# A change to a kernel

A Trainium2 kernel in raw Bass. Each change is traced through the code before it is run; then its result is given, and at the end why.

## The inputs

From the reference program:

~~~python
kernel_name = 'mk_cond_seq_d4_seqx_r2_7553a3'
~~~

The reference program's inputs, by name, type and shape:

~~~text
x: float32 [8, 512, 512]
cond_256: float32 [8, 128]
L0_cond_norm_w: float32 [512, 128]
L0_cond_up_w: float32 [4096, 512]
L0_cond_down_w: float32 [512, 2048]
L1_cond_Wd: float32 [128, 512]
L1_cond_bd: float32 [128]
L1_cond_Wu: float32 [512, 128]
L1_cond_bu: float32 [512]
L1_cond_Wdd: float32 [65536, 128]
L1_cond_bdd: float32 [65536]
L1_cond_Wdu: float32 [65536, 128]
L1_cond_bdu: float32 [65536]
L2_cond_weight: float32 [512]
L2_cond_bias: float32 [512]
L2_cond_lin_w: float32 [512, 128]
L2_cond_lin_b: float32 [512]
L3_cond_attn_gamma_w: float32 [512, 128]
L3_cond_attn_beta_w: float32 [512, 128]
L3_cond_W_q: float32 [512, 512]
L3_cond_W_k: float32 [512, 512]
L3_cond_W_v: float32 [512, 512]
L3_cond_W_o: float32 [512, 512]
L3_cond_attn_alpha_w: float32 [512, 128]
L3_cond_ffn_gamma_w: float32 [512, 128]
L3_cond_ffn_beta_w: float32 [512, 128]
L3_cond_gate_w: float32 [2048, 512]
L3_cond_hidden_w: float32 [2048, 512]
L3_cond_out_w: float32 [512, 2048]
L3_cond_out_b: float32 [512]
L3_cond_ffn_alpha_w: float32 [512, 128]
~~~

## The kernel

This version passes the check below. Parts that the changes do not touch are left out, as marked.

~~~python
from contextlib import ExitStack
import concourse.bass as bass
from concourse import mybir
F32 = mybir.dt.float32
F16 = mybir.dt.float16
BF16 = mybir.dt.bfloat16
ALU = mybir.AluOpType
ACT = mybir.ActivationFunctionType
AX = mybir.AxisListType
P = 128
NB, S, D = 8, 512, 512
C = D // P
FF = 2048
NJ = FF // P
NH, DH = 16, 32
# ... lines 16 to 18 left out
UP_PIECES = 8
DOWN_PIECES = 4
# ... lines 21 to 28 left out
UP_SCALE = 64.0
ACT_SCALE = 16.0
W_SCALE = 16.0
ROUND = 12582912.0
MAX_SCALE = 64.0
SCORE_SCALE = (NH / D) ** 0.5
G_SCALE = 16.0
# ... lines 36 to 44 stand in the diff
PV_LINB, PV_W, PV_B, PV_BU, PV_OUTB = range(5)
def layer0(nc, t, dram):
    with ExitStack() as ctx:
        def sb(name, shape, dt=F32):
            return ctx.enter_context(nc.sbuf_tensor(name, shape, dt))
        def sem(name):
            return ctx.enter_context(nc.semaphore(name))
        up_hi = sb("up_hi", [P, NJ, C, 2 * P], F16)
        up_lo = sb("up_lo", [P, NJ, C, 2 * P], F16)
        down_q = sb("down_q", [P, NJ, D], BF16)
# ... lines 55 to 73 left out
        base_b = sb("base_b", [P, 2, D])
# ... lines 75 to 79 left out
        ps_u = ctx.enter_context(nc.psum_tensor("ps_u", [P, 4, S], F32))
        ps_hy = ctx.enter_context(nc.psum_tensor("ps_hy", [P, 2, S], F32))
        ps_max = ctx.enter_context(nc.psum_tensor("ps_max", [P, S], F32))
# ... lines 83 to 115 left out
        scaled = sem("scaled")
# ... lines 117 to 125 left out
        with nc.Block() as block:
            @block.sync
            def _(sp):
# ... lines 129 to 131 left out
                for dst, src in ((t["ident"], "ident"), (t["pvec"], "pvec"), (t["bd"], "bd"),
                                 (t["base"], "base_w"), (base_b, "base_b")):
                    sp.dma_start(dst[:], dram[src]).then_inc(const_in, 16)
                for n in range(SETUP_PIECES):
# ... lines 136 to 138 left out
                    if n < UP_PIECES:
                        src = dram["up"][n]
                    else:
                        src = dram["down"][(n - UP_PIECES) % DOWN_PIECES]
# ... lines 143 to 204 left out
                    nc.tensor.matmul(ps_sq[:], t["ones"][:], sumsq[:], start=True, stop=True)\
# ... lines 206 to 222 left out
                nc.tensor.matmul(ps_max[:, 0:1], t["ones"][:], abs_tot[:], start=True, stop=True).then_inc(wsum, 1)
# ... lines 224 to 274 left out
            def _(act):
                def squares(n):
                    act.wait_ge(x_next_in, 16 * (n + 1))
                    for c in range(C):
                        if c < 2:
                            act.wait_ge(h0_ready, C * n)
                        else:
                            act.wait_ge(square_used, n * C + c - 1)
                        nc.scalar.activation(tmp[:, c % 2, :], x_next[:, c, :], ACT.Square).then_inc(square_done, 1)
# ... lines 284 to 287 left out
                def root(n):
                    act.wait_ge(sumsq_done, n + 1)
                    if n is not 0:
                        act.wait_ge(h0_ready, C * n)
                    nc.scalar.activation(rstd[:], ps_sq[:], ACT.Sqrt, bias=t["eps6"][:], scale=1.0 / D)\
                        .then_inc(sqrt_done, 1)
# ... lines 294 to 312 left out
                def batch(b, last):
                    for j in range(NJ):
# ... lines 315 to 319 left out
                        nc.scalar.activation(gelu[:, j % 2, :], ps_u[:, 2 * (j % 2) + 1, :], ACT.Gelu,
                                             scale=1.0 / (UP_SCALE * ACT_SCALE)).then_inc(gelu_done, 1)
# ... lines 322 to 342 left out
            def _(dve):
                def add_squares(n):
# ... lines 345 to 348 left out
                    for c in range(2, C):
                        dve.wait_ge(square_done, C * n + c + 1)
                        dve.wait_ge(square_used, C * n + c)
                        add = nc.vector.tensor_tensor(sumsq[:], sumsq[:], tmp[:, c % 2, :], ALU.add)
# ... lines 353 to 355 left out
                def normalise(n):
                    dve.wait_ge(sqrt_done, n + 1)
                    nc.vector.reciprocal(rstd[:], rstd[:]).then_inc(rstd_ready, 1)
                    dve.wait_ge(rstd_ready, n + 1)
                    dve.wait_ge(derived, 7)
                    for c in range(C + 1):
                        if c < C:
                            if c >= 2:
                                dve.wait_ge(h0_ready, C * n + c - 1)
                            nc.vector.scalar_tensor_tensor(out=tmp[:, c % 2, :], in0=x_next[:, c, :],
                                                           scalar=t["cn"][:, CN_NORM, c, bass.ds(n, 1)],
                                                           in1=rstd[:], op0=ALU.mult, op1=ALU.mult)\
                                .then_inc(hf_done, 1)
                        if c >= 1:
                            dve.wait_ge(hi_done, C * n + c)
                            nc.vector.tensor_tensor(h0_lo[:, c - 1, :], tmp[:, (c - 1) % 2, :],
                                                    h0_hi[:, c - 1, :], ALU.subtract).then_inc(h0_ready, 1)
# ... lines 373 to 406 left out
                nc.vector.tensor_reduce(abs_tot[:], abs_sum[:], AX.X, ALU.add).then_inc(wstep, 1)
# ... lines 408 to 411 left out
                nc.vector.tensor_scalar(w_mean127[:], w_mean[:], 1.0 / 127.0, None, ALU.mult).then_inc(wstep, 1)
                nc.vector.reciprocal(w_scale[:], w_mean[:]).then_inc(wstep, 1)
# ... lines 414 to 425 left out
                def batch(b, last):
                    for j in range(NJ):
                        dve.wait_ge(gelu_done, NJ * b + j + 1)
                        nc.vector.scalar_tensor_tensor(out=h[:, j, :], in0=ps_u[:, 2 * (j % 2), :],
                                                       scalar=1.0 / (UP_SCALE * ACT_SCALE), in1=gelu[:, j % 2, :],
                                                       op0=ALU.mult, op1=ALU.mult).then_inc(h_done, 1)
# ... lines 432 to 442 left out
                    nc.vector.reciprocal(inv_max[:], ps_max[:]).then_inc(max_read, 1)
                    nc.vector.tensor_copy(max_row[:], ps_max[:]).then_inc(max_read, 1)
                    dve.wait_ge(max_read, 4 * b + 3)
                    for g in range(5):
                        if g < 4:
                            part = h[:, 4 * g:4 * g + 4, :]
                            nc.vector.scalar_tensor_tensor(out=part, in0=part, scalar=127.0,
                                                           in1=inv_max[:].unsqueeze(1).broadcast_to((P, 4, S)),
                                                           op0=ALU.mult, op1=ALU.mult).then_inc(scaled, 1)
                        if g >= 1:
                            dve.wait_ge(scaled, 4 * b + g)
                            dve.wait_ge(q_ready, 4 * b + g - 1)
                            nc.vector.tensor_scalar(q[g - 1], h[:, 4 * g - 4:4 * g, :], ROUND, ROUND,
                                                    ALU.add, ALU.subtract).then_inc(q_ready, 1)
                    dve.wait_ge(q_ready, 4 * b + 4)
                    dve.sem_inc(max_read, 1)
                    if not last:
                        normalise(b + 1)
                    dve.wait_ge(x_res_in, 16 * b + 16)
                    for c in range(C):
# ... lines 463 to 465 left out
                        nc.vector.scalar_tensor_tensor(out=gelu[:, c % 2, :], in0=ps_u[:, c, :], scalar=w_mean127[:],
                                                       in1=max_row[:], op0=ALU.mult, op1=ALU.mult).then_inc(y_part, 1)
                        dve.wait_ge(y_part, C * b + c + 1)
                        nc.vector.tensor_tensor(x_res[:, c, :], gelu[:, c % 2, :], x_res[:, c, :], ALU.add)\
# ... lines 470 to 474 left out
def layers123(nc, t, dram):
    with ExitStack() as ctx:
        def sb(name, shape, dt=F32):
            return ctx.enter_context(nc.sbuf_tensor(name, shape, dt))
        def sem(name):
            return ctx.enter_context(nc.semaphore(name))
        w_hi = sb("w_hi", [P, 4, C, D], F16)
        w_lo = sb("w_lo", [P, 4, C, D], F16)
        xa = sb("xa", [P, C, S])
        xr = sb("xr", [P, C, S])
# ... lines 485 to 491 stand in the diff
        a_hi = sb("a_hi", [P, C, S], F16)
        a_lo = sb("a_lo", [P, C, S], F16)
        qs = sb("qs", [P, NH, S], F16)
        ks = sb("ks", [P, NH, S], F16)
        vs = sb("vs", [P, 4, NH, 3 * DH], F16)
        prob = sb("prob", [P, 2, 4, S])
        p_hi = sb("p_hi", [P, 2, 4, S], F16)
        p_lo = sb("p_lo", [P, 2, 4, S], F16)
        av = sb("av", [3 * DH, 2, 4, S])
        nrm = sb("nrm", [P, 2, 3, S])
# ... lines 502 to 505 left out
        halves = prob[:].rearrange("p a k s -> p (a k s)").bitcast(F16).rearrange("p (t c s) -> p t c s", t=4, c=C)
        ps_s = ctx.enter_context(nc.psum_tensor("ps_s", [P, 4, S], F32))
        ps_t = ctx.enter_context(nc.psum_tensor("ps_t", [P, 2, S], F32))
        ps_av = ctx.enter_context(nc.psum_tensor("ps_av", [P, S], F32))
        ps_m = ctx.enter_context(nc.psum_tensor("ps_m", [P, S], F32))
# ... lines 511 to 513 left out
        presets = sem("presets")
# ... lines 515 to 517 left out
        prep_mm = sem("prep_mm")
        m_free = sem("m_free")
        dn_done = sem("dn_done")
        x2_done = sem("x2_done")
        pair_done = sem("pair_done")
        total_ready = sem("total_ready")
        xc_done = sem("xc_done")
# ... lines 525 to 530 stand in the diff
        a_hi_done = sem("a_hi_done")
        a_done = sem("a_done")
        xr_copied = sem("xr_copied")
# ... lines 534 to 540 left out
        neg_ready = sem("neg_ready")
        row_mm = sem("row_mm")
# ... lines 543 to 555 stand in the diff
        x4_done = sem("x4_done")
        x4_stored = sem("x4_stored")
        STACKS = 2 * 4 * 3
        def m_use(b, k, last=False):
            return PREP_STEPS + (NH + PREP_STEPS) * b + PREP_SLOTS[k] + 1 + k
        def m_use_row(b, h, last):
            before = 0 if last else sum(s < h for s in PREP_SLOTS)
            return PREP_STEPS + (NH + PREP_STEPS) * b + h + before
        with nc.Block() as block:
            @block.sync
            def _(sp):
                sp.dma_start(xa[:], dram["y"][0]).then_inc(x1_in, 16)
# ... lines 568 to 570 left out
                def stack(n):
                    for part, dst, base in ((0, qs, 0), (1, ks, 4)):
                        sp.wait_ge(qkv_lo, 12 * n + base + 4)
                        for r, src in enumerate((0, 1, 0) if part == 0 else (0, 0, 1)):
                            for j in range(4):
                                sp.dma_start(dst[DH * r:DH * r + DH, j:NH:4, :],
                                             halves[DH * j:DH * j + DH, 2 * part + src, :, :])\
                                    .then_inc(stack_in, 16)
                load_raw(0)
                for i in range(4):
                    if i >= 2:
                        sp.wait_ge(w_lo_done, i - 1)
                    sp.dma_start(prob[:, i % 2, :, :], dram["w_attn"][i]).then_inc(w_in[i % 2], 16)
                stack(0)
                def batch(b, last):
                    if not (isinstance(b, int) and b == 0):
                        sp.wait_ge(x4_stored, 16 * b)
                    sp.wait_ge(a_part, C * b + C)
                    sp.dma_start(xr[:], xa[:]).then_inc(xr_copied, 16)
                    if not last:
                        sp.wait_ge(xr_copied, b * 16 + 16)
                        sp.dma_start(xa[:], dram["y"][b + 1]).then_inc(x1_in, 16)
                        sp.wait_ge(wb_done, b + 1)
# ... lines 594 to 601 stand in the diff
                                             av[DH * i:DH * i + DH, g % 2, j, :]).then_inc(nrm_in[g % 2], 16)
                    if not last:
# ... lines 604 to 608 left out
                    batch(b, False)
                batch(NB - 1, True)
# ... lines 611 to 629 stand in the diff
                batch(NB - 1, True)
            @block.tensor
            def _(pe):
                def prep(n, k, use):
                    pe.wait_ge(m_free, use)
                    if k == 0:
                        pe.wait_ge(x1_in, n * 16 + 16)
                        pe.wait_ge(wb_done, n + 1)
                        for c in range(C):
                            mm = nc.tensor.matmul(ps_m[:], wb[:, 0, c * P:(c + 1) * P], xa[:, c, :],
                                                  start=(c == 0), stop=(c == C - 1))
# ... lines 641 to 649 stand in the diff
                        end = i == len(pairs) - 1
                        nc.tensor.matmul(out, l_hi, r_hi, start=(i == 0), stop=False)
                        nc.tensor.matmul(out, l_hi, r_lo, start=False, stop=False)
                        mm = nc.tensor.matmul(out, l_lo, r_hi, start=False, stop=end)
                    return mm
                def project(n):
                    pe.wait_ge(a_done, n + 1)
                    for m in range(12):
# ... lines 658 to 660 left out
                        elif not (isinstance(n, int) and n == 0):
# ... lines 662 to 670 left out
                def project_out(b, last):
                    pe.wait_ge(o_done, C * b + C)
# ... lines 673 to 680 left out
                def attend(b, last):
                    pe.wait_ge(stack_in, (16 * STACKS) * b + 16 * STACKS)
# ... lines 683 to 689 stand in the diff
                                    pe.wait_ge(max_half, (2 * NH) * b + 2 * i - 1 + f)
                                for qb in (2 * f, 2 * f + 1):
# ... lines 692 to 705 stand in the diff
                            for qb in range(4):
# ... lines 707 to 732 stand in the diff
                    if not last:
                        project(b + 1)
# ... lines 735 to 740 left out
            def _(act):
                def relu(n):
                    act.wait_ge(prep_mm, PREP_STEPS * n + 1)
                    nc.scalar.activation(dn[:], ps_m[:], ACT.Relu, bias=t["bd"][:]).then_inc(dn_done, 1)
                    act.wait_ge(dn_done, n + 1)
                    act.sem_inc(m_free, 1)
                def squares(n, k):
                    if k == 0:
                        act.wait_ge(xc_done, n + 1)
                    else:
# ... lines 751 to 759 stand in the diff
                    act.wait_ge(a_part, C * n + C)
                    nc.scalar.activation(a_hi[:], sq[:], ACT.Copy).then_inc(a_hi_done, 1)
                def project(n):
                    if not (isinstance(n, int) and n == 0):
                        act.wait_ge(p_lo_pool, (2 * NH) * n)
                        act.wait_ge(p_lo_dve, NH * n)
                    for m in range(12):
                        act.wait_ge(qkv_mm, 12 * n + m + 1)
                        if m < 8:
                            dst, src = halves[:, 2 * (m // 4), m % 4, :], ps_s[:, m % 4, :]
                        else:
                            dst = vs[:, m % 4, :, 0:DH]
# ... lines 772 to 778 stand in the diff
                root(0, 0)
                squares(0, 1)
                root(0, 1)
                a_high(0)
                for i in range(4):
                    act.wait_ge(w_in[i % 2], 16 * (i // 2 + 1))
                    nc.scalar.activation(w_hi[:, i, :, :], prob[:, i % 2, :, :], ACT.Copy, scale=W_SCALE)\
                        .then_inc(w_hi_done, 1)
# ... lines 787 to 799 stand in the diff
                            for kb in range(4):
                                act.wait_ge(t_ready, (4 * NH) * b + 4 * h + kb + 1)
                                if kb == 0 and not (isinstance(b, int) and b * NH + h < 2):
                                    act.wait_ge(p_lo_pool, (2 * NH) * b + 2 * h - 2)
# ... lines 804 to 829 stand in the diff
                batch(0, False)
                with act.Fori(1, NB - 1) as b:
                    batch(b, False)
                batch(NB - 1, True)
            @block.vector
            def _(dve):
# ... lines 836 to 842 stand in the diff
                                                   op0=ALU.mult, op1=ALU.add).then_inc(wb_done, 1)
                def adapter_out(n, c):
                    dve.wait_ge(prep_mm, PREP_STEPS * n + c + 2)
                    nc.vector.scalar_tensor_tensor(out=xa[:, c, :], in0=ps_m[:], scalar=t["pvec"][:, PV_BU, c:c + 1],
# ... lines 847 to 874 stand in the diff
                        else:
                            scale, bias = t["cn"][:, CN_AG, c, bass.ds(n, 1)], t["cn"][:, CN_AB, c, bass.ds(n, 1)]
                        nc.vector.tensor_scalar(dst[:, c, :], dst[:, c, :], scale, bias, ALU.mult, ALU.add)\
                            .then_inc(x3_part if k == 0 else a_part, 1)
                    if k == 0:
                        dve.wait_ge(x3_part, C * n + C)
                        dve.sem_inc(x3_done, 1)
                def a_low(n):
                    dve.wait_ge(a_hi_done, n + 1)
                    nc.vector.tensor_tensor(a_lo[:], sq[:], a_hi[:], ALU.subtract).then_inc(a_done, 1)
                def project(n):
                    for m in range(12):
                        dve.wait_ge(qkv_hi, 12 * n + m + 1)
                        src = ps_s[:, m % 4, :]
                        if m < 8:
                            dst, hi = halves[:, 2 * (m // 4) + 1, m % 4, :], halves[:, 2 * (m // 4), m % 4, :]
                        else:
                            dst, hi = vs[:, m % 4, :, DH:2 * DH], vs[:, m % 4, :, 0:DH]
# ... lines 893 to 922 stand in the diff
                    nc.vector.scalar_tensor_tensor(out=w_lo[:, i, :, :], in0=prob[:, i % 2, :, :], scalar=W_SCALE,
                                                   in1=w_hi[:, i, :, :], op0=ALU.mult, op1=ALU.subtract)\
# ... lines 925 to 931 stand in the diff
                                if f == 0 and not (isinstance(b, int) and b * NH + i < 1):
                                    dve.wait_ge(neg_ready, NH * b + i)
# ... lines 934 to 936 left out
                            if not (isinstance(b, int) and b * NH + i < 1):
                                dve.wait_ge(row_mm, NH * b + i)
                            nc.vector.tensor_scalar(neg_max[:, :, 0], q_max[:], -1.0 / MAX_SCALE, None, ALU.mult)\
                                .then_inc(neg_hi, 1)
                            dve.wait_ge(neg_hi, NH * b + i + 1)
# ... lines 942 to 983 stand in the diff
                        dve.wait_ge(out_mm, C * b + c + 1)
                        nc.vector.scalar_tensor_tensor(out=xr[:, c, :], in0=ps_s[:, c, :],
                                                       scalar=t["cn"][:, CN_AA, c, bass.ds(b, 1)],
                                                       in1=xr[:, c, :], op0=ALU.mult, op1=ALU.add)\
# ... lines 988 to 992 left out
def layer3_ffn(nc, t, dram):
    with ExitStack() as ctx:
        def sb(name, shape, dt=F32):
            return ctx.enter_context(nc.sbuf_tensor(name, shape, dt))
        def sem(name):
            return ctx.enter_context(nc.semaphore(name))
        gh_hi = sb("gh_hi", [P, NJ, C, 2 * P], F16)
        gh_lo = sb("gh_lo", [P, NJ, C, 2 * P], F16)
        out_hi = sb("out_hi", [P, NJ, D], F16)
        out_lo = sb("out_lo", [P, NJ, D], F16)
# ... lines 1003 to 1014 left out
        ps_u = ctx.enter_context(nc.psum_tensor("ps_u_c", [P, 4, S], F32))
        ps_o = ctx.enter_context(nc.psum_tensor("ps_o", [P, 2, S], F32))
# ... lines 1017 to 1032 left out
        pair_done = sem("pair_done_c")
# ... lines 1034 to 1041 left out
        with nc.Block() as block:
            @block.sync
            def _(sp):
                sp.dma_start(x_next[:], dram["x4"][0]).then_inc(x_next_in, 16)
                for n in range(FFN_PIECES):
                    if n >= FFN_RING:
                        sp.wait_ge(piece_lo, n - FFN_RING + 1)
                    src = dram["gate_hidden"][n] if n < UP_PIECES else dram["out_w"][n - UP_PIECES]
                    sp.dma_start(ring[:, n % FFN_RING, :], src).then_inc(ring_in[n % FFN_RING], 16)
# ... lines 1051 to 1065 left out
            def _(pe):
                def sum_squares(n):
                    pe.wait_ge(sumsq_ready, n + 1)
                    nc.tensor.matmul(ps_sq[:], t["ones"][:], sumsq[:], start=True, stop=True)\
                        .then_inc(sumsq_done, 1)
                sum_squares(0)
                def batch(b, last):
                    pe.wait_ge(f_ready, C * b + C)
                    for j in range(NJ):
# ... lines 1075 to 1078 left out
                        for part in range(2):
                            bank = ps_u[:, 2 * (j % 2) + part, :]
                            for c in range(C):
# ... lines 1082 to 1085 left out
                                mm = nc.tensor.matmul(bank, lo, f_hi[:, c, :], start=False, stop=(c == C - 1))
# ... lines 1087 to 1089 left out
                    for c in range(C):
# ... lines 1091 to 1094 left out
                        for j in range(NJ):
# ... lines 1096 to 1102 left out
                            mm = nc.tensor.matmul(ps_o[:, c % 2, :], lo, g_hi[:, j, :], start=False,
# ... lines 1104 to 1110 left out
            def _(act):
                def squares(n):
                    act.wait_ge(x_next_in, 16 * n + 16)
                    for c in range(C):
                        if c >= 2:
                            act.wait_ge(square_used, n * C + c - 1)
                        elif not (isinstance(n, int) and n == 0):
                            act.wait_ge(f_ready, C * n)
                        nc.scalar.activation(tmp[:, c % 2, :], x_next[:, c, :], ACT.Square).then_inc(square_done, 1)
# ... lines 1120 to 1123 left out
                def root(n):
                    act.wait_ge(sumsq_done, n + 1)
                    nc.scalar.activation(rstd[:], ps_sq[:], ACT.Sqrt, bias=t["eps6"][:], scale=1.0 / D)\
                        .then_inc(sqrt_done, 1)
                def piece(n):
                    act.wait_ge(ring_in[n % FFN_RING], 16 * (n // FFN_RING + 1))
                    dst = (gh_hi[:, 2 * n:2 * n + 2, :, :].rearrange("p j c f -> p (j c f)") if n < UP_PIECES else
# ... lines 1131 to 1139 left out
                def batch(b, last):
                    for j in range(NJ + 1):
                        if j < NJ:
# ... lines 1143 to 1145 left out
                            nc.scalar.activation(silu[:, j % 2, :], ps_u[:, 2 * (j % 2) + 1, :], ACT.Silu,
                                                 scale=1.0 / W_SCALE).then_inc(silu_done, 1)
# ... lines 1148 to 1174 left out
                def normalise(n):
                    dve.wait_ge(sqrt_done, n + 1)
                    nc.vector.reciprocal(rstd[:], rstd[:]).then_inc(rstd_ready, 1)
                    dve.wait_ge(rstd_ready, n + 1)
                    for c in range(C + 1):
                        if c < C:
                            part = tmp[:, c % 2, :]
                            if c >= 2:
                                dve.wait_ge(f_ready, C * n + c - 1)
                            nc.vector.tensor_tensor(part, x_next[:, c, :], rstd[:], ALU.mult).then_inc(n_done, 1)
                            dve.wait_ge(n_done, C * n + c + 1)
                            nc.vector.tensor_scalar(part, part, t["cn"][:, CN_FG, c, bass.ds(n, 1)],
                                                    t["cn"][:, CN_FB, c, bass.ds(n, 1)], ALU.mult, ALU.add)\
                                .then_inc(f_done, 1)
                        if c >= 1:
                            dve.wait_ge(f_hi_done, C * n + c)
                            nc.vector.tensor_tensor(f_lo[:, c - 1, :], tmp[:, (c - 1) % 2, :],
                                                    f_hi[:, c - 1, :], ALU.subtract).then_inc(f_ready, 1)
# ... lines 1193 to 1303 left out
~~~

## The check

Each version is built for the chip and then run in the instruction-level simulator with its race detector on. The run must end, and the outputs must be finite and agree with the reference within bounds. A version can fail by a data race, a semaphore race, a deadlock, NaN or inf, wrong values, a read of memory that it has not written, or a refusal by the build. The simulator fills memory that was never written with NaN and refuses most reads of bytes that still belong to an earlier tile.

## Change 1, to the kernel above

~~~diff
--- before.py
+++ after.py
@@ -36,9 +36,14 @@
 assert G_SCALE == W_SCALE
 FFN_RING = 2
 FFN_PIECES = UP_PIECES + DOWN_PIECES
-PREP_STEPS = 8
-PREP_SLOTS = [4, 5, 6, 7, 8, 10, 12, 14]
-NORM_SLOTS = [7, 11, 15]
+PREP_STEPS = 10
+MEAN_STEP = 1 + C
+SUM_SLOTS = [5, 8, 12]
+SQUARE_SLOTS = [7, 11]
+SCALE_SLOTS = [10, 14]
+HIGH_SLOT = 16
+PREP_SLOTS = [0, 1, 2, 3, 4, 6, 9, 10, 13, 14]
+NORM_SLOTS = [8, 12, 16]
 MAX_GROUPS = [0, 4, 8, 12, 15, 16]
 MAX_STEPS = 2 * (len(MAX_GROUPS) - 1) - 1
 CN_NORM, CN_LIN, CN_AG, CN_AB, CN_AA, CN_FG, CN_FB, CN_FA = range(8)
@@ -485,7 +490,9 @@
         sq = sb("sq", [P, C, S])
         pair = sb("pair", [P, 2, S])
         total = sb("total", [P, S])
-        rs = sb("rs", [P, S])
+        root_col = sb("root_col", [P, 4])
+        inv_col = sb("inv_col", [P, 4])
+        mean = sb("mean", [P, P])
         raw = sb("raw", [P, 2 * NB, HY_BANK])
         wb = sb("wb", [P, 2, D])
         dn = sb("dn", [P, S])
@@ -525,6 +532,7 @@
         sq_done = sem("sq_done")
         root_done = sem("root_done")
         inv_done = sem("inv_done")
+        scaled = sem("scaled")
         x3_part = sem("x3_part")
         x3_done = sem("x3_done")
         a_part = sem("a_part")
@@ -543,13 +551,15 @@
         row_ready = sem("row_ready")
         t_ready = sem("t_ready")
         exp_done = sem("exp_done")
-        p_hi_done = sem("p_hi_done")
+        p_hi_act = sem("p_hi_act")
+        p_hi_dve = sem("p_hi_dve")
         p_lo_pool = sem("p_lo_pool")
         p_lo_dve = sem("p_lo_dve")
         av_mm = sem("av_mm")
         av_copied = sem("av_copied")
         nrm_in = [sem(f"nrm_in{i}") for i in range(2)]
         nrm_step = sem("nrm_step")
+        nrm_inv = sem("nrm_inv")
         o_hi_done = sem("o_hi_done")
         o_done = sem("o_done")
         out_mm = sem("out_mm")
@@ -594,8 +604,6 @@
                         load_raw(b + 1)
                     for g in range(4):
                         sp.wait_ge(av_copied, NH * b + 4 * g + 4)
-                        if not (isinstance(b, int) and b == 0 and g < 2):
-                            sp.wait_ge(nrm_step, 16 * b + max(4 * g - 4, 0))
                         for i in range(3):
                             for j in range(4):
                                 sp.dma_start(nrm[DH * j:DH * j + DH, g % 2, i, :],
@@ -611,19 +619,48 @@
                 sp.wait_ge(x4_stored, 16 * NB)
             @block.gpsimd
             def _(pool):
+                nc.gpsimd.memset(mean[:], 1.0 / D).then_inc(presets, 1)
+                pool.wait_ge(presets, 1)
                 nc.gpsimd.memset(vs[:, :, :, 2 * DH:3 * DH], 1.0).then_inc(presets, 1)
-                pool.wait_ge(presets, 1)
+                pool.wait_ge(presets, 2)
                 nc.gpsimd.memset(ks[3 * DH:P, :, :], MAX_SCALE).then_inc(presets, 1)
+                def add_chunks(n, k):
+                    if k == 0:
+                        src = xa
+                        pool.wait_ge(x2_done, C * n + C)
+                    else:
+                        src = sq
+                        pool.wait_ge(sq_done, 2 * n + k)
+                    nc.gpsimd.tensor_tensor(pair[:], src[:, 0:2, :], src[:, 2:4, :], ALU.add).then_inc(pair_done, 1)
+                    pool.wait_ge(pair_done, 3 * n + k + 1)
+                    nc.gpsimd.tensor_tensor(total[:], pair[:, 0, :], pair[:, 1, :], ALU.add).then_inc(total_ready, 1)
+                def normalise(b, g):
+                    pool.wait_ge(nrm_in[g % 2], b * (2 * 192) + 192 * (g // 2 + 1))
+                    n = nrm[:, g % 2, :, :]
+                    nc.gpsimd.tensor_tensor(n[:, 0, :], n[:, 0, :], n[:, 1, :], ALU.add).then_inc(nrm_step, 1)
+                    pool.wait_ge(nrm_inv, C * b + g + 1)
+                    pool.wait_ge(nrm_step, 12 * b + 3 * g + 1)
+                    nc.gpsimd.tensor_tensor(n[:, 0, :], n[:, 0, :], n[:, 2, :], ALU.mult).then_inc(nrm_step, 1)
+                add_chunks(0, 0)
+                add_chunks(0, 1)
+                add_chunks(0, 2)
                 def batch(b, last):
-                    for h in range(NH):
-                        pool.wait_ge(p_hi_done, (2 * NH) * b + 2 * h + 1)
+                    for i in range(2, NH + 2):
+                        h = i - 2
+                        pool.wait_ge(p_hi_act, NH * b + h + 1)
                         if not (isinstance(b, int) and b * NH + h < 2):
                             pool.wait_ge(av_mm, NH * b + h - 1)
                         nc.gpsimd.tensor_tensor(p_lo[:, h % 2, 0:2, :], prob[:, h % 2, 0:2, :],
                                                 p_hi[:, h % 2, 0:2, :], ALU.subtract).then_inc(p_lo_pool, 1)
-                        pool.wait_ge(p_hi_done, (2 * NH) * b + 2 * h + 2)
+                        pool.wait_ge(p_hi_dve, NH * b + h + 1)
                         nc.gpsimd.tensor_tensor(p_lo[:, h % 2, 2, :], prob[:, h % 2, 2, :],
                                                 p_hi[:, h % 2, 2, :], ALU.subtract).then_inc(p_lo_pool, 1)
+                        if not last:
+                            if i in SUM_SLOTS:
+                                add_chunks(b + 1, SUM_SLOTS.index(i))
+                        if i in NORM_SLOTS:
+                            normalise(b, NORM_SLOTS.index(i))
+                    normalise(b, 3)
                 batch(0, False)
                 with pool.Fori(1, NB - 1) as b:
                     batch(b, False)
@@ -641,9 +678,20 @@
                     elif k <= C:
                         pe.wait_ge(dn_done, n + 1)
                         mm = nc.tensor.matmul(ps_m[:], wb[:, 1, (k - 1) * P:k * P], dn[:], start=True, stop=True)
+                    elif k == MEAN_STEP:
+                        pe.wait_ge(total_ready, 3 * n + 1)
+                        mm = nc.tensor.matmul(ps_m[:], mean[:], total[:], start=True, stop=True)
+                    elif (k - MEAN_STEP) % 2 == 1:
+                        pe.wait_ge(total_ready, 3 * n + 2 + (k - MEAN_STEP) // 2)
+                        for i in range(4):
+                            mm = nc.tensor.matmul(ps_m[:, i:i + 1], total[:, i * P:(i + 1) * P], mean[:, 0:1],
+                                                  start=True, stop=True)
                     else:
-                        pe.wait_ge(total_ready, 3 * n + k - C)
-                        mm = nc.tensor.matmul(ps_m[:], t["ones"][:], total[:], start=True, stop=True)
+                        pe.wait_ge(inv_done, 2 * n + (k - MEAN_STEP) // 2)
+                        for i in range(4):
+                            mm = nc.tensor.matmul(ps_m[:, i * P:(i + 1) * P],
+                                                  inv_col[:, i:i + 1].broadcast_to((P, P)), t["ident"][:],
+                                                  start=True, stop=True)
                     mm.then_inc(prep_mm, 1)
                 def three_parts(out, pairs):
                     for i, (l_hi, l_lo, r_hi, r_lo) in enumerate(pairs):
@@ -683,7 +731,7 @@
                     pe.wait_ge(qkv_lo, 12 * b + 12)
                     if not (isinstance(b, int) and b == 0):
                         pe.wait_ge(x4_done, C * b)
-                    for i in range(NH + 2):
+                    for i in range(NH + 3):
                         if i < NH:
                             for f in range(2):
                                 if i >= 1:
@@ -692,14 +740,35 @@
                                     mm = nc.tensor.matmul(ps_s[:, qb, :], qs[0:3 * DH, i, qb * P:(qb + 1) * P],
                                                           ks[0:3 * DH, i, :], start=True, stop=True)
                                 mm.then_inc(s_ready, 1)
-                        if 1 <= i <= NH:
-                            h = i - 1
-                            pe.wait_ge(row_ready, NH * b + h + 1)
-                            for kb in range(4):
-                                if not (isinstance(b, int) and (b * NH + h) * 4 + kb < 2):
-                                    pe.wait_ge(exp_done, (4 * NH) * b + 4 * h + kb - 1)
-                                nc.tensor.matmul(ps_t[:, kb % 2, :], ks[0:3 * DH + 2, h, kb * P:(kb + 1) * P],
-                                                 qs[0:3 * DH + 2, h, :], start=True, stop=True).then_inc(t_ready, 1)
+                        if i - 1 in PREP_SLOTS and not last:
+                            k = PREP_SLOTS.index(i - 1)
+                            prep(b + 1, k, m_use(b, k))
+                        for f in range(2):
+                            if 1 <= i <= NH:
+                                h = i - 1
+                                if f == 0:
+                                    pe.wait_ge(row_ready, NH * b + h + 1)
+                                for kb in (2 * f, 2 * f + 1):
+                                    if not (isinstance(b, int) and (b * NH + h) * 4 + kb < 2):
+                                        pe.wait_ge(exp_done, (4 * NH) * b + 4 * h + kb - 1)
+                                    nc.tensor.matmul(ps_t[:, kb % 2, :], ks[0:3 * DH + 2, h, kb * P:(kb + 1) * P],
+                                                     qs[0:3 * DH + 2, h, :], start=True, stop=True)\
+                                        .then_inc(t_ready, 1)
+                            if i >= 3:
+                                h = i - 3
+                                if f == 0:
+                                    pe.wait_ge(p_lo_pool, (2 * NH) * b + 2 * h + 2)
+                                    pe.wait_ge(p_lo_dve, NH * b + h + 1)
+                                    if not (isinstance(b, int) and b * NH + h < 1):
+                                        pe.wait_ge(av_copied, NH * b + h)
+                                for kb in (2 * f, 2 * f + 1):
+                                    v = vs[:, kb, h, :]
+                                    nc.tensor.matmul(ps_av[0:3 * DH, :], v, p_hi[:, h % 2, kb, :],
+                                                     start=(kb == 0), stop=False)
+                                    mm = nc.tensor.matmul(ps_av[0:3 * DH, :], v, p_lo[:, h % 2, kb, :],
+                                                          start=False, stop=(kb == 3))
+                                if f == 1:
+                                    mm.then_inc(av_mm, 1)
                         if i < NH:
                             pe.wait_ge(neg_ready, NH * b + i + 1)
                             pe.wait_ge(m_free, m_use_row(b, i, last))
@@ -707,26 +776,10 @@
                                 mm = nc.tensor.matmul(ps_m[0:2, qb * P:(qb + 1) * P], neg_max[:, qb, :],
                                                       t["ident16"][:], start=True, stop=True)
                             mm.then_inc(row_mm, 1)
-                        if i in PREP_SLOTS and not last:
-                            k = PREP_SLOTS.index(i)
-                            prep(b + 1, k, m_use(b, k))
-                        if i >= 2:
-                            h = i - 2
-                            pe.wait_ge(p_lo_pool, (2 * NH) * b + 2 * h + 2)
-                            pe.wait_ge(p_lo_dve, NH * b + h + 1)
-                            if not (isinstance(b, int) and b * NH + h < 1):
-                                pe.wait_ge(av_copied, NH * b + h)
-                            for kb in range(4):
-                                v = vs[:, kb, h, :]
-                                nc.tensor.matmul(ps_av[0:3 * DH, :], v, p_hi[:, h % 2, kb, :],
-                                                 start=(kb == 0), stop=False)
-                                mm = nc.tensor.matmul(ps_av[0:3 * DH, :], v, p_lo[:, h % 2, kb, :],
-                                                      start=False, stop=(kb == 3))
-                            mm.then_inc(av_mm, 1)
+                pe.wait_ge(presets, 3)
                 for k in range(PREP_STEPS):
                     prep(0, k, k)
                 pe.wait_ge(w_lo_done, 4)
-                pe.wait_ge(presets, 2)
                 project(0)
                 def batch(b, last):
                     attend(b, last)
@@ -751,9 +804,9 @@
                         act.wait_ge(x3_done, n + 1)
                     nc.scalar.activation(sq[:], xa[:], ACT.Square).then_inc(sq_done, 1)
                 def root(n, k):
-                    act.wait_ge(prep_mm, PREP_STEPS * n + 7 + k)
-                    nc.scalar.activation(rs[:], ps_m[:], ACT.Sqrt, bias=t["eps5" if k == 0 else "eps6"][:],
-                                         scale=1.0 / D).then_inc(root_done, 1)
+                    act.wait_ge(prep_mm, PREP_STEPS * n + MEAN_STEP + 2 + 2 * k)
+                    nc.scalar.activation(root_col[:], ps_m[:, 0:4], ACT.Sqrt, bias=t["eps5" if k == 0 else "eps6"][:])\
+                        .then_inc(root_done, 1)
                     act.wait_ge(root_done, 2 * n + k + 1)
                     act.sem_inc(m_free, 1)
                 def a_high(n):
@@ -772,7 +825,7 @@
                             src = ps_s[:, m % 4, :].rearrange("p (h d) -> p h d", d=DH)
                         nc.scalar.activation(dst, src, ACT.Copy, scale=1.0 / W_SCALE).then_inc(qkv_hi, 1)
                 def o_high(b, g):
-                    act.wait_ge(nrm_step, 16 * b + 4 * g + 3)
+                    act.wait_ge(nrm_step, 12 * b + 3 * g + 2)
                     nc.scalar.activation(o_hi[:, g, :], nrm[:, g % 2, 0, :], ACT.Copy).then_inc(o_hi_done, 1)
                 relu(0)
                 squares(0, 0)
@@ -787,13 +840,11 @@
                 act.wait_ge(w_lo_done, 4)
                 project(0)
                 def batch(b, last):
-                    for i in range(NH + 2):
+                    for i in range(NH + 3):
                         if not last:
-                            if i == 11:
-                                squares(b + 1, 0)
-                            if i == 13:
-                                squares(b + 1, 1)
-                            if i == 15:
+                            if i - 1 in SQUARE_SLOTS:
+                                squares(b + 1, SQUARE_SLOTS.index(i - 1))
+                            if i == HIGH_SLOT:
                                 a_high(b + 1)
                         if 1 <= i <= NH:
                             h = i - 1
@@ -804,26 +855,33 @@
                                     act.wait_ge(p_lo_dve, NH * b + h - 1)
                                 nc.scalar.activation(prob[:, h % 2, kb, :], ps_t[:, kb % 2, :], ACT.Exp,
                                                      scale=SCORE_SCALE).then_inc(exp_done, 1)
+                        if i >= 3:
+                            h = i - 3
+                            act.wait_ge(av_mm, NH * b + h + 1)
+                            if h % 4 == 0 and not (isinstance(b, int) and b * NH + h < 8):
+                                act.wait_ge(nrm_step, 12 * b + (3 * (h // 4) - 3))
+                            nc.scalar.activation(av[:, (h // 4) % 2, h % 4, :], ps_av[0:3 * DH, :], ACT.Copy)\
+                                .then_inc(av_copied, 1)
+                        if not last:
+                            if i - 1 == PREP_SLOTS[0]:
+                                relu(b + 1)
+                            if i - 1 in PREP_SLOTS[MEAN_STEP + 1::2]:
+                                root(b + 1, (PREP_SLOTS.index(i - 1) - MEAN_STEP) // 2)
                         if i < NH:
                             act.wait_ge(row_mm, NH * b + i + 1)
                             nc.scalar.activation(qs[3 * DH:3 * DH + 2, i, :], ps_m[0:2, :], ACT.Copy)\
                                 .then_inc(row_ready, 1)
                             act.wait_ge(row_ready, NH * b + i + 1)
                             act.sem_inc(m_free, 1)
-                        if not last:
-                            if i == PREP_SLOTS[0]:
-                                relu(b + 1)
-                            if i in PREP_SLOTS[6:]:
-                                root(b + 1, PREP_SLOTS.index(i) - 6)
-                        if i >= 2:
-                            h = i - 2
-                            act.wait_ge(av_mm, NH * b + h + 1)
-                            if h % 4 == 0:
-                                act.wait_ge(nrm_step, 16 * b + max(4 * (h // 4) - 4, 0))
-                            nc.scalar.activation(av[:, (h // 4) % 2, h % 4, :], ps_av[0:3 * DH, :], ACT.Copy)\
-                                .then_inc(av_copied, 1)
-                        if i in NORM_SLOTS:
-                            o_high(b, NORM_SLOTS.index(i))
+                        if 1 <= i <= NH:
+                            h = i - 1
+                            act.wait_ge(exp_done, (4 * NH) * b + 4 * h + 2)
+                            if not (isinstance(b, int) and b * NH + h < 2):
+                                act.wait_ge(av_mm, NH * b + h - 1)
+                            nc.scalar.activation(p_hi[:, h % 2, 0:2, :], prob[:, h % 2, 0:2, :], ACT.Copy)\
+                                .then_inc(p_hi_act, 1)
+                        if i - 1 in NORM_SLOTS:
+                            o_high(b, NORM_SLOTS.index(i - 1))
                     if not last:
                         project(b + 1)
                     o_high(b, 3)
@@ -836,7 +894,7 @@
                 def adapter_weights(n):
                     dve.wait_ge(raw_in, n * 16 + 16)
                     if not (isinstance(n, int) and n == 0):
-                        dve.wait_ge(prep_mm, PREP_STEPS * n - 3)
+                        dve.wait_ge(prep_mm, PREP_STEPS * (n - 1) + MEAN_STEP)
                     nc.vector.scalar_tensor_tensor(out=wb[:].rearrange("p a d -> p (a d)"),
                                                    in0=raw[:].rearrange("p a m -> p (a m)"), scalar=0.1,
                                                    in1=t["base"][:].rearrange("p a d -> p (a d)"),
@@ -847,28 +905,27 @@
                                                    in1=xa[:, c, :], op0=ALU.add, op1=ALU.add).then_inc(x2_done, 1)
                     dve.wait_ge(x2_done, C * n + c + 1)
                     dve.sem_inc(m_free, 1)
-                def add_chunks(n, k):
-                    src = xa if k == 0 else sq
-                    if k > 0:
-                        dve.wait_ge(sq_done, 2 * n + k)
-                    nc.vector.tensor_tensor(pair[:], src[:, 0:2, :], src[:, 2:4, :], ALU.add).then_inc(pair_done, 1)
-                    dve.wait_ge(pair_done, 3 * n + k + 1)
-                    nc.vector.tensor_tensor(total[:], pair[:, 0, :], pair[:, 1, :], ALU.add).then_inc(total_ready, 1)
                 def centre(n):
                     dve.wait_ge(prep_mm, PREP_STEPS * n + 6)
                     nc.vector.scalar_tensor_tensor(out=xa[:], in0=ps_m[:].unsqueeze(1).broadcast_to((P, C, S)),
-                                                   scalar=-1.0 / D, in1=xa[:], op0=ALU.mult, op1=ALU.add)\
+                                                   scalar=-1.0, in1=xa[:], op0=ALU.mult, op1=ALU.add)\
                         .then_inc(xc_done, 1)
                     dve.wait_ge(xc_done, n + 1)
                     dve.sem_inc(m_free, 1)
+                def inverse(n, k):
+                    dve.wait_ge(root_done, 2 * n + k + 1)
+                    if not (isinstance(n, int) and n == 0 and k == 0):
+                        dve.wait_ge(scaled, 2 * n + k)
+                    nc.vector.reciprocal(inv_col[:], root_col[:]).then_inc(inv_done, 1)
                 def scale_by_inverse(n, k):
-                    dve.wait_ge(root_done, 2 * n + k + 1)
-                    nc.vector.reciprocal(rs[:], rs[:]).then_inc(inv_done, 1)
-                    dve.wait_ge(inv_done, 4 * n + 2 * k + 1)
+                    dve.wait_ge(prep_mm, PREP_STEPS * n + MEAN_STEP + 3 + 2 * k)
                     dst = xa if k == 0 else sq
-                    nc.vector.tensor_tensor(dst[:], xa[:], rs[:].unsqueeze(1).broadcast_to((P, C, S)), ALU.mult)\
-                        .then_inc(inv_done, 1)
-                    dve.wait_ge(inv_done, 4 * n + 2 * k + 2)
+                    nc.vector.tensor_tensor(dst[:], xa[:], ps_m[:].unsqueeze(1).broadcast_to((P, C, S)), ALU.mult)\
+                        .then_inc(scaled, 1)
+                    dve.wait_ge(scaled, 2 * n + k + 1)
+                    dve.sem_inc(m_free, 1)
+                def condition(n, k):
+                    dst = xa if k == 0 else sq
                     for c in range(C):
                         if k == 0:
                             scale, bias = t["w2"][:, c:c + 1], t["tar"][:, c, bass.ds(n, 1)]
@@ -893,30 +950,24 @@
                             src = src.rearrange("p (h d) -> p h d", d=DH)
                         nc.vector.scalar_tensor_tensor(out=dst, in0=src, scalar=1.0 / W_SCALE, in1=hi,
                                                        op0=ALU.mult, op1=ALU.subtract).then_inc(qkv_lo, 1)
-                def normalise(b, g):
+                def norm_inverse(b, g):
                     dve.wait_ge(nrm_in[g % 2], b * (2 * 192) + 192 * (g // 2 + 1))
-                    n = nrm[:, g % 2, :, :]
-                    nc.vector.reciprocal(n[:, 2, :], n[:, 2, :]).then_inc(nrm_step, 1)
-                    nc.vector.tensor_tensor(n[:, 0, :], n[:, 0, :], n[:, 1, :], ALU.add).then_inc(nrm_step, 1)
-                    dve.wait_ge(nrm_step, 16 * b + 4 * g + 2)
-                    nc.vector.tensor_tensor(n[:, 0, :], n[:, 0, :], n[:, 2, :], ALU.mult).then_inc(nrm_step, 1)
+                    nc.vector.reciprocal(nrm[:, g % 2, 2, :], nrm[:, g % 2, 2, :])\
+                        .then_inc(nrm_inv, 1)
                 def o_low(b, g):
                     dve.wait_ge(o_hi_done, C * b + g + 1)
                     nc.vector.tensor_tensor(o_lo[:, g, :], nrm[:, g % 2, 0, :], o_hi[:, g, :], ALU.subtract)\
                         .then_inc(nrm_step, 1)
-                    dve.wait_ge(nrm_step, 16 * b + 4 * g + 4)
+                    dve.wait_ge(nrm_step, 12 * b + 3 * g + 3)
                     dve.sem_inc(o_done, 1)
                 adapter_weights(0)
                 for c in range(C):
                     adapter_out(0, c)
-                dve.wait_ge(x2_done, C)
-                add_chunks(0, 0)
-                dve.wait_ge(prep_mm, 6)
                 centre(0)
-                add_chunks(0, 1)
-                scale_by_inverse(0, 0)
-                add_chunks(0, 2)
-                scale_by_inverse(0, 1)
+                for k in range(2):
+                    inverse(0, k)
+                    scale_by_inverse(0, k)
+                    condition(0, k)
                 a_low(0)
                 for i in range(4):
                     dve.wait_ge(w_hi_done, i + 1)
@@ -925,7 +976,7 @@
                         .then_inc(w_lo_done, 1)
                 project(0)
                 def batch(b, last):
-                    for i in range(NH + 1):
+                    for i in range(NH + 2):
                         if i < NH:
                             for f in range(2):
                                 dve.wait_ge(s_ready, (2 * NH) * b + 2 * i + f + 1)
@@ -942,42 +993,38 @@
                             nc.vector.scalar_tensor_tensor(out=neg_max[:, :, 1], in0=q_max[:],
                                                            scalar=-1.0 / MAX_SCALE, in1=neg_max[:, :, 0],
                                                            op0=ALU.mult, op1=ALU.subtract).then_inc(neg_ready, 1)
-                        if i >= 1:
-                            h = i - 1
+                        if not last:
+                            if i - 1 in PREP_SLOTS[1:5]:
+                                adapter_out(b + 1, PREP_SLOTS.index(i - 1) - 1)
+                            if i - 1 == PREP_SLOTS[5]:
+                                centre(b + 1)
+                            if i - 1 in PREP_SLOTS[MEAN_STEP + 1::2]:
+                                inverse(b + 1, (PREP_SLOTS.index(i - 1) - MEAN_STEP) // 2)
+                            if i - 1 in SCALE_SLOTS:
+                                scale_by_inverse(b + 1, SCALE_SLOTS.index(i - 1))
+                        if i >= 2:
+                            h = i - 2
                             if not (isinstance(b, int) and b * NH + h < 2):
                                 dve.wait_ge(av_mm, NH * b + h - 1)
-                            for f in range(2):
-                                dve.wait_ge(exp_done, (4 * NH) * b + 4 * h + 2 * f + 2)
-                                nc.vector.tensor_copy(p_hi[:, h % 2, 2 * f:2 * f + 2, :],
-                                                      prob[:, h % 2, 2 * f:2 * f + 2, :]).then_inc(p_hi_done, 1)
-                            dve.wait_ge(p_hi_done, (2 * NH) * b + 2 * h + 2)
+                            dve.wait_ge(exp_done, (4 * NH) * b + 4 * h + 4)
+                            nc.vector.tensor_copy(p_hi[:, h % 2, 2:4, :], prob[:, h % 2, 2:4, :]).then_inc(p_hi_dve, 1)
+                            dve.wait_ge(p_hi_dve, NH * b + h + 1)
                             nc.vector.tensor_tensor(p_lo[:, h % 2, 3, :], prob[:, h % 2, 3, :], p_hi[:, h % 2, 3, :],
                                                     ALU.subtract).then_inc(p_lo_dve, 1)
                         if not last:
-                            if i == PREP_SLOTS[0] - 1:
+                            if i == 0:
                                 adapter_weights(b + 1)
-                            if i in PREP_SLOTS[1:5]:
-                                adapter_out(b + 1, PREP_SLOTS.index(i) - 1)
-                            if i == PREP_SLOTS[4]:
-                                add_chunks(b + 1, 0)
-                            if i == PREP_SLOTS[5]:
-                                centre(b + 1)
-                            if i == 11:
-                                add_chunks(b + 1, 1)
-                            if i == PREP_SLOTS[6]:
-                                scale_by_inverse(b + 1, 0)
-                            if i == 13:
-                                add_chunks(b + 1, 2)
-                            if i == PREP_SLOTS[7]:
-                                scale_by_inverse(b + 1, 1)
-                            if i == 15:
+                            if i - 1 in SCALE_SLOTS:
+                                condition(b + 1, SCALE_SLOTS.index(i - 1))
+                            if i - 1 == HIGH_SLOT:
                                 a_low(b + 1)
                         if i in NORM_SLOTS:
-                            normalise(b, NORM_SLOTS.index(i))
-                            o_low(b, NORM_SLOTS.index(i))
+                            norm_inverse(b, NORM_SLOTS.index(i))
+                        if i - 1 in NORM_SLOTS:
+                            o_low(b, NORM_SLOTS.index(i - 1))
+                    norm_inverse(b, 3)
                     if not last:
                         project(b + 1)
-                    normalise(b, 3)
                     o_low(b, 3)
                     dve.wait_ge(xr_copied, b * 16 + 16)
                     for c in range(C):
~~~

### Trace

1. Hunks in order.
 - Constants: `PREP_STEPS` 8 to 10, with new slot lists.
 - Buffers: `rs` goes; `root_col`, `inv_col` and `mean` arrive.
 - Semaphores: `scaled`, `nrm_inv`, and `p_hi_done` split into `p_hi_act`/`p_hi_dve`.
 - SP: the `nrm_step` wait before the `nrm` DMAs is dropped.
 - Pool: a `mean` memset, `add_chunks`, and the add and multiply of `normalise`.
 - PE: new `prep` steps on `ps_m`, AV moved to `i - 3` and split in halves, prep moved to `i - 1`.
 - ACT: `root` on four columns, half of `p_hi`, moved AV copy, new `nrm_step` values (12 per batch).
 - DVE: `inverse`, `scale_by_inverse`, `condition`, `norm_inverse`, later `p_hi`, `o_low` one trip later.

2. New PE arithmetic. k=5: `mean` is 1/512 everywhere, so `ps_m` holds the mean in every row, and `centre` now uses -1.0. k=6 and 8: column i of `ps_m` is `total[:, iP:(i+1)P].T @ mean[:,0:1]`, shape [128,1]. `root` drops the 1/D scale, which `mean` already carries. k=7 and 9: the stationary operand is `inv_col` column i with step 0 and the moving operand is `ident`, so output [m,q] = inv[q], the broadcast wanted. Each matmul is complete in itself and columns are disjoint, so repeated clears of the written bits do no harm. Four blocks fill one 2 KiB bank. The values agree.

3. `mean` before its first read: the memset is preset 1, vs 2, ks 3, and PE has `pe.wait_ge(presets, 3)` before `prep(0, ...)`. `root_col` is written by `root`, `inv_col` by `inverse`, each before its reader by `root_done` or `inv_done`.

4. `m_free` totals. The steps are released by relu, four `adapter_out`, `centre`, `root`, `scale_by_inverse`, `root`, `scale_by_inverse`: 10. Rows give 16, so 26 per batch. Prep k with slot s runs at i=s+1, after rows 0..s: `PREP_SLOTS[k] + 1 + k`. For b=0, k=5, s=6: 10+7+5=22. Row h follows the preps with s<h, as `m_use_row` counts. Row 7: 10+7+6=23. The last batch has no preps and `before = 0`. The single-user chain holds.

5. `prep_mm` waits: `adapter_weights(1)` waits 5, after the five uses of `wb`. `centre` waits 10n+6, `root` 10n+7 or +9, and `scale_by_inverse` 10n+8 or +10. `total_ready` is 3n+1, +2, +3; `inv_done` is 2n+1, +2. All match.

6. Does anything stall? In batch b, x2 completes at DVE i=5 and Pool adds at i=5 after head 3. PE uses it at i=7 and DVE centres at i=7. ACT squares at i=8, Pool adds at 8, PE is at 10, root and inverse at 10, PE broadcast at 11, DVE scale and condition at 11. ACT squares at 12, Pool adds at 12, PE at 14, PE at 15, condition at 15, `a_high` at 16, `a_low` at 17. At i=10 ACT copies head 7 before `root`; PE's AV for head 7 needs Pool and DVE work of trip 9 only. `adapter_weights(b + 1)` at i=0 needs SP's load, which depends on the preceding batch. No cycle appears.

7. Reuse of `pair` and `total` by Pool. The second `add_chunks` waits `sq_done`, which follows `xc_done`, `prep_mm` 6 and thus PE's read of `total`. The third follows `x3_done`, which follows step k=6. The next batch's first waits x2, behind the `m_free` chain. `inv_col` is guarded by `dve.wait_ge(scaled, 2 * n + k)`. These are ordered by semaphores, not by queue order, which the Trainium skill's GPSIMD page would not accept between cores.

8. `p_hi` and `prob`. ACT writes `p_hi` chunks 0:2 after `av_mm` h-1 and DVE chunks 2:4 after the same count. PE waits `p_lo_pool` 2h+2 and `p_lo_dve` h+1, which cover both halves. The exp for h waits 2h-2 and h-1, so head h-2 is no longer read. `ps_av` is guarded by `av_copied` h. Closed.

9. The removed SP wait on `nrm`. Group 2 reuses slot 0. SP waits `av_copied` 12, which follows ACT's copy of head 8, which waited `nrm_step` 12b+3, the `o_low` of group 0. Head 12 waits 12b+6. Head 0 of the next batch waits 12b-3. The data reuse itself is covered, and `av` likewise.

10. `nrm_step` now has two incrementing engines: Pool add, Pool multiply, DVE `o_low`, meant as 1, 2, 3 per group. Can Pool's next add arrive before DVE's third? Group 1's add runs at Pool i=12 after `p_hi_dve` of head 10, issued at DVE i=12, while `o_low(b, 0)` and its wait were at DVE i=9: ordered. Group 2's add at Pool i=16 follows DVE i=16, and `o_low(b, 1)` was at i=13: ordered.

11. Group 3. Pool calls `normalise(b, 3)` straight after i=17. Its newest DVE evidence is `p_hi_dve` for head 15, and on DVE i=17 that copy stands before `a_low` and before `o_low(b, 2)`. The add waits only `nrm_in[1]` at 384b+384. That DMA follows `av_copied` 16, from ACT i=18, which follows `av_mm` 16. PE needed `p_lo_dve` 16, again ahead of `o_low(b, 2)` on DVE. ACT has issued `o_high(b, 2)` at i=17, but does not wait for `o_low`; its head-12 wait reached only 12b+6.

12. So with b=0 the value is 8 after Pool's group 2. DVE's `o_low(0, 2)` adds one and waits `nrm_step` 9. Pool's group 3 add also adds one, with nothing ordering the two. If Pool's lands first, 9 is met while `o_low` is in flight, and `o_done` rises early. Pool's own wait for 10 needs both, and `o_high(b, 3)` at 11 needs all, so later values remain sound. The wait for 9 can nevertheless be met by different increments. This occurs in every batch; only the DMA delay of roughly 2 µs makes the intended order usual.

13. Remaining places. `sem("scaled")` repeats a name that `layer0` used in an exited context; the Trainium skill does not say whether names must differ, so this is a minor build risk. DVE's `scale_by_inverse` takes one PSUM input, which is legal, and Pool touches only SBUF. Hidden waits on `presets` cannot be judged.

14. The strongest finding is the unordered pair of increments on `nrm_step`: Pool's group 3 add against DVE's `o_low(b, 2)`, with DVE's wait for 12b+9 between them. Values and progress look right on ordinary timing, so the forecast is a report from the race detector about this semaphore. A pass remains possible if the detector judges only the observed order.

Verdict before the run: it fails with a semaphore race (chance of passing: 27 in 100).

### Result

The version failed with a semaphore race.

~~~text
SemaphoreRace: Pool (I-3640) increments semaphore 190:nrm_step from 9 to 10 and is not ordered after DVE (I-8334)'s wait for it >= 9, which can be met by DVE (I-8332) (incremented it to 9) and also by this update: on hardware the wait may pass after either.
~~~

## Trying a fix

Step 12 found it: Pool (I-3640) is the group 3 add, raising nrm_step from 9 to 10; DVE (I-8332) is the subtraction of o_low(0, 2), reaching 9; I-8334 is its wait for 9. The add must follow that subtraction's completion.

~~~diff
--- before.py
+++ after.py
@@ -638,4 +638,5 @@
                     pool.wait_ge(nrm_in[g % 2], b * (2 * 192) + 192 * (g // 2 + 1))
                     n = nrm[:, g % 2, :, :]
+                    pool.wait_ge(nrm_step, 12 * b + 3 * g)
                     nc.gpsimd.tensor_tensor(n[:, 0, :], n[:, 0, :], n[:, 1, :], ALU.add).then_inc(nrm_step, 1)
                     pool.wait_ge(nrm_inv, C * b + g + 1)
~~~

Each Pool add now follows every increment that earlier waits counted; for group 3 it waits for 12b+9. The same line orders all groups, including the batch boundary. No cycle appears: o_low(b, 2) needs ACT's o_high(b, 2) and Pool's group 2 product, while a_low needs a_high, none of which needs Pool's group 3. A fault hidden behind the first report, or in left-out lines, is the main risk. Chance of passing: 82 in 100.

The patched version passed the check.

The pass confirms the cause and the cure. It gives up one overlap: Pool's group 3 add can no longer run beside `o_low(b, 2)`. For groups 0 to 2 `p_hi_dve` already gave the order, so there the wait is redundant. Following DVE's wait would also do. The patched version was not run on a chip.

## Why change 1 failed

For a wait for at least a count, an increment that the wait did not count is safe when it is ordered after the wait, or after the increments that the wait counted. It races when it is ordered after neither and the wait can also be met by it in place of one that the wait counted. This is settled from the tools' source.

Before the change all `nrm_step` increments were made on DVE, in its program order.

On a chip the wait could pass early, but the printed code shows no harmed data: PE waits for `o_done` 4, Pool's multiply for 10 and `o_high(b, 3)` for 11, none reachable without `o_low(0, 2)`. Likely only the checker objects; not run on a chip.

The trace in hindsight. Steps 11 and 12 decided it, and their values hold. One number is false. Step 9: "Head 0 of the next batch waits 12b-3"; that is the wait of batch b's own head 0, and the next batch's is 12(b+1)-3 = 12b+9. Its conclusion on reuse stands.

Step 13's doubt about the name "scaled" is settled, since the failing version built and ran, and the patched version keeps that name. Its remark on hidden `presets` waits rested on left-out lines; the pass of the patched version shows no failure there in the simulator. Step 10's ordering for groups 1 and 2 agrees with the code.

To carry over. When part of a sequence counted on one semaphore moves to a second engine, check for each wait on that semaphore, on whichever engine, that every increment it does not count is ordered after that wait or after the increments it counts, above all at the last group issued outside the loop.
